# A change to a kernel

A Trainium2 kernel in raw Bass. Each change is traced through the code before it is run; then its result is given, and at the end why.

## The inputs

From the reference program:

~~~python
kernel_name = 'mk_decoder_postln_d1_seqx_r2_33f22c'
~~~

The reference program's inputs, by name, type and shape:

~~~text
x: float32 [8, 100, 512]
ctx_1024: float32 [8, 722, 512]
L0_attn_key: float32 [1024, 4, 512]
L0_attn_value: float32 [1024, 4, 512]
L0_attn_u_w: float32 [1024, 512]
L0_attn_u_b: float32 [1024]
L0_attn_v_w: float32 [1024, 512]
L0_attn_v_b: float32 [1024]
L0_attn_o_w: float32 [512, 1024]
L0_attn_o_b: float32 [512]
L0_attn_pos: float32 [8, 1023]
L0_attn_zero: float32 [8, 1]
L0_attn_neg: float32 [8, 1023]
L0_xattn_Wq: float32 [512, 512]
L0_xattn_bq: float32 [512]
L0_xattn_Wk: float32 [512, 512]
L0_xattn_bk: float32 [512]
L0_xattn_Wv: float32 [512, 512]
L0_xattn_bv: float32 [512]
L0_xattn_Wo: float32 [512, 512]
L0_xattn_bo: float32 [512]
L0_ffn_W1: float32 [8, 2048, 512]
L0_ffn_W2: float32 [8, 512, 2048]
L0_ffn_Wr: float32 [8, 512]
~~~

## The kernel

This version passes the check below. Parts that the changes do not touch are left out, as marked.

~~~python
from collections import namedtuple
import numpy as np
import concourse.bass as bass
from concourse import mybir
F32 = mybir.dt.float32
F32R = mybir.dt.float32r
I32 = mybir.dt.int32
ALU = mybir.AluOpType
ACT = mybir.ActivationFunctionType
AX = mybir.AxisListType.X
P = 128
N, L, D = 8, 100, 512
T = N * L
HT = T // 2
KD = D // P
TILES = -(-T // P)
# ... lines 17 to 24 left out
E, DFF = 8, 2048
CAPS = (240, 240, 240, 240, 240, 184, 152, 128)
CMAX = CAPS[0]
CT = -(-CMAX // P)
CE = CAPS[1]
LATE = (2, 5, 3, 7, 4, 6)
FINAL = len(LATE) - 1
CF = CAPS[LATE[FINAL]]
MAX_OVER = 7
POS1 = MAX_OVER + 1
# ... lines 35 to 40 stand in the diff
HF = CF // 2
AHEAD = 3
NPICK = 9
RING = 4
# ... lines 45 to 47 left out
WO_FROM = 3
WARM = 5
WARM_LAST = 5
WARM_RANK = 9
WARM_SLOT = 3
WARM_FILL = 8
# ... lines 54 to 60 stand in the diff
FIRST = 12
ORDER = [(1, 0), (1, 1), (2, 0), (1, 2), (2, 1), (1, 3), (2, 2), (2, 3)]
PER = len(ORDER)
EXTRA = 2
FIRST_LOOP = FIRST + PER - 1
TURN = [(1, 0), (2, 3), (1, 1), (2, 0), (1, 2), (2, 1), (1, 3), (2, 2)]
LATE_PIECES = len(LATE) * PER + 1
assert FIRST % RING == 0 and PER % RING == 0
Late = namedtuple("Late", "n")
def rows(t):
    return min(P, T - t * P)
# ... lines 72 to 78 stand in the diff
            offset = top[0]
            top[0] += -(-int(np.prod(shape[1:])) * 4 // 32) * 32
        return nc.alloc_sbuf_tensor_at(name, list(shape), dt, offset=offset)
    FEAT = KD * T * 4
# ... lines 83 to 109 left out
    moe_top = [region_a]
    def sb_moe(name, shape, dt=F32):
        o = moe_top[0]
        moe_top[0] += int(np.prod(shape[1:])) * 4
        assert moe_top[0] <= region_c
        return sb(name, shape, dt, o)
    xg = sb_moe("xg", [P, CT, D])
    xg_cat = sb_moe("xg_cat", [P, KD, 2, CMAX], F32R)
# ... lines 118 to 123 stand in the diff
    final_lo = sb("final_lo", [P, 2, D], F32R, region_a)
    pick_buf = [sb_moe(f"pick{i}", [P, D]) for i in range(4)]
    x2_hi = sb("x2_hi", [P, TILES, D], F32R, region_a + FEAT)
    x2_lo = sb("x2_lo", [P, TILES, D], F32R, region_a + FEAT + TILES * D * 4)
    slot0 = sb("slot0", [P, TILES, CMAX], F32R, region_a + FEAT + 2 * TILES * D * 4)
    assert region_a + FEAT + (2 * D + CMAX) * TILES * 4 <= region_c
# ... lines 130 to 136 left out
    ident = sb("ident", [P, P])
# ... lines 138 to 140 left out
    before = sb("before", [P, P])
# ... lines 142 to 144 left out
    zeros = sb("zeros", [P, D])
# ... lines 146 to 173 left out
    slots = sb("slots", [P, CMAX])
    n_over_blocks = sb("n_over_blocks", [P, 1], I32)
    row1 = sb("row1", [P, TILES], I32)
    row2 = sb("row2", [P, TILES], I32)
    gate1 = sb("gate1", [P, TILES])
    gate2 = sb("gate2", [P, TILES])
    gate_f = sb("gate_f", [P, TILES])
# ... lines 181 to 186 stand in the diff
        o = router_top[0]
        router_top[0] += -(-int(np.prod(shape[1:])) * 4 // 32) * 32
        assert router_top[0] <= region_c + 2 * FEAT
        return sb(name, shape, dt, o)
    S3 = [P, TILES, E]
    logits = sb_router("logits", S3)
    lg_exp = sb_router("lg_exp", S3)
# ... lines 194 to 212 left out
    which = sb_router("which", [P, E, E])
# ... lines 214 to 217 left out
    n_over = sb_router("n_over", [P, E])
    over_sum = sb_router("over_sum", [P, E, E])
    over_end = sb_router("over_end", [P, E])
    jump = sb_router("jump", [P, E])
    past = sb_router("past", [P, POS1, E])
    of_over = sb_router("of_over", [P, POS1])
    at1 = sb_router("at1", [P, TILES])
# ... lines 225 to 230 stand in the diff
    holders = sb("holders", [P, TILES, CF], F32, holders_at)
    bank = nc.alloc_psum_tensor("bank", [P, 8, 512], F32)
    def sem(name):
        return nc.alloc_semaphore(name)
# ... lines 235 to 269 left out
    g1_mm, cross_out, h_sum = early_late("g1_mm"), early_late("cross_out"), early_late("h_sum")
    h_act, h_split_hi, h_split = early_late("h_act"), early_late("h_split_hi"), early_late("h_split")
    g2_mm, y_read, y_out = early_late("g2_mm"), early_late("y_read"), early_late("y_out")
    filled, loop_turned, early_out = sem("filled"), sem("loop_turned"), sem("early_out")
# ... lines 274 to 280 stand in the diff
    out_ready = sem("out_ready")
    out_ready_pool = sem("out_ready_pool")
    dve_step = sem("dve_step")
    V_ORDER = [0, 4, 5, 6, 1, 2, 3]
    X_PARTS = [(slice(0, 2), slice(0, HT)), (slice(2, KD), slice(0, HT)), (slice(0, KD), slice(HT, T))]
# ... lines 286 to 296 left out
        which, q = ORDER[i - FIRST]
# ... lines 298 to 300 left out
    def after(g):
        return Late(g.n + 1) if isinstance(g, Late) else g + 1
    def cap(g):
        return CAPS[LATE[g.n]] if isinstance(g, Late) else CE
    def parts(c):
        n = -(-c // P)
        return [(s, s * c // n, c // n) for s in range(n)]
    def signal(pair, g, shift=0):
        return pair[1] if isinstance(g, Late) and g.n >= shift else pair[0]
# ... lines 310 to 314 left out
    def piece_slot(g, j):
        return (FIRST + ORDER.index(TURN[j])) % RING if is_first(g) else (FIRST_LOOP + j) % RING
# ... lines 317 to 323 left out
    def piece_loaded(g, j):
        slot = piece_slot(g, j)
# ... lines 326 to 329 left out
        which, q = TURN[(j - 1) % PER]
# ... lines 331 to 337 left out
    def rows_out(n):
        return 16 * sum(len(parts(CAPS[LATE[m - 1]] if m else CE)) for m in range(n + 1))
# ... lines 340 to 342 left out
    with nc.Block() as block:
        @block.sync
        def _(sp):
            def load_piece(i):
                if i >= RING:
                    sp.wait_ge(w_lo, i - RING + 1)
                src = pieces[i] if i < FIRST else ffn_pieces[i - FIRST]
                sp.dma_start(raw[i % RING][:], src).then_inc(w_in[i % RING], 16)
            def load_x(c):
                ks, cols = X_PARTS[c]
                sp.dma_start(x_f[:, ks, cols], x_feat[:, ks, cols]).then_inc(xt_in[c], 16)
            load_x(0)
            sp.dma_start(raw[0][:, 0:1024], pieces[V0][:, 0:1024]).then_inc(v0_in, 16)
            load_x(1)
            sp.dma_start(raw[0][:, 1024:2048], pieces[V0][:, 1024:2048]).then_inc(w_in[0], 16)
            load_x(2)
            sp.dma_start(x[:, 0:FULL, :], x_tok[0:FULL * P].rearrange("(t p) d -> p t d", p=P)).then_inc(x_in, 16)
            sp.dma_start(x[0:LAST, FULL, :], x_tok[FULL * P:T]).then_inc(x_in, 16)
            load_piece(U0)
            sp.dma_start(v_bias[:], v_b.partition_broadcast(P)).then_inc(small_in, 16)
            sp.dma_start(ub_col[:], u_b).then_inc(small_in, 16)
            sp.dma_start(taps[:], mix_taps).then_inc(small_in, 16)
            sp.dma_start(bq_col[:], bq).then_inc(small_in, 16)
            sp.dma_start(bk_col[:], bk).then_inc(small_in, 16)
            sp.dma_start(wr[:], router_w).then_inc(small_in, 16)
            load_piece(U1)
            load_piece(V1)
            sp.dma_start(o_bias[:], o_b.partition_broadcast(P)).then_inc(o_bias_in, 16)
            load_piece(O0)
            sp.wait_ge(zero_set, 1)
            for r0 in range(0, ROWS, P):
                sp.dma_start(routed[r0:r0 + P], zeros[:]).then_inc(zeroed, 16)
# ... lines 375 to 377 left out
            sp.wait_ge(v_biased, 2 * TILES)
            sp.dma_start(att_bias[:], bv_bo.partition_broadcast(P)).then_inc(bias2_in, 16)
            for i in range(CTX1, FIRST):
                load_piece(i)
            def load_first(q):
                i = FIRST + q
                sp.wait_ge(w_lo, i - RING + 1)
                sp.dma_start(raw[i % RING][:], ffn_pieces[q]).then_inc(w_in[i % RING], 16)
            def source(j, mine, behind):
                which, q = TURN[j]
                expert = behind if (which, q) == (2, 3) else mine
                at = ORDER.index((which, q))
                if expert is None:
                    return ffn_pieces[at]
                return ffn_pieces[bass.ds(expert * PER + at, 1)].rearrange("a p n -> (a p) n")
            def load_ahead(g, j, from_):
                slot = piece_slot(g, j)
                sp.wait_ge(*piece_count(w_lo, w_lo_late, g, j - RING, blocks))
                sp.dma_start(raw[slot][:], from_).then_inc((w_in_late if isinstance(g, Late) else w_in)[slot], 16)
            def expert_at(pos):
                at = of_block[0:1, pos:pos + 1] if isinstance(pos, int) else of_block[0:1, bass.ds(pos, 1)]
# ... lines 399 to 405 stand in the diff
                load_first(q)
            sp.wait_ge(blocks_ready, 1)
            blocks = sp.value_load(n_over_blocks[0:1, 0:1], min_val=0, max_val=MAX_OVER) + 2
# ... lines 409 to 411 left out
            with sp.Fori(1, blocks) as g:
# ... lines 413 to 428 left out
            for t in range(TILES):
                if t in ON_POOL:
                    sp.wait_ge(out_ready_pool, ON_POOL.index(t) + 1)
                else:
                    sp.wait_ge(out_ready, t + 1 - sum(u < t for u in ON_POOL))
                sp.dma_start(out[t * P:t * P + rows(t)], x[0:rows(t), t, :]).then_inc(out_done, 16)
            sp.wait_ge(out_done, 16 * TILES)
        @block.gpsimd
        def _(pool):
            pool.memset(ident[:], 0.0).then_inc(consts, 1)
# ... lines 439 to 461 left out
            pool.memset(zeros[:], 0.0).then_inc(zero_set, 1)
# ... lines 463 to 465 left out
            for s in range(E):
                pool.memset(sizes[:, 0, :, s:s + 1], float(CAPS[s])).then_inc(consts, 1)
                pool.memset(sizes[:, 1, :, s:s + 1], float(OFF[s])).then_inc(consts, 1)
            pool.wait_ge(o_bias_in, 16)
            pool.tensor_scalar(o_bias[:], o_bias[:], 0.5, None, ALU.mult).then_inc(half_bias, 1)
# ... lines 471 to 473 left out
            for t in range(TILES):
                a = x[0:rows(t), t, :]
                pool.tensor_tensor(a, a, o_bias[0:rows(t)], ALU.add).then_inc(res1, 1)
            pool.wait_ge(bias2_in, 16)
            pool.wait_ge(x1t_mm, TILES)
            for r, ts in ((P, slice(0, FULL)), (LAST, slice(FULL, TILES))):
                a = x[0:r, ts, :]
                pool.tensor_tensor(a, a, bc(att_bias[0:r, 1:2, :], a.shape), ALU.add).then_inc(res2, 1)
            for n in range(N):
                for r in range(2):
                    pool.wait_ge(s_max, 2 * n + r + 1)
                    s = heads8(probs, n, r)
                    pool.tensor_tensor(s, s, bc(row_max[:, n % 2, 8 * r:8 * r + 8].unsqueeze(2), [L, 8, L]),
                                       ALU.subtract).then_inc(s_sub, 1)
# ... lines 488 to 499 left out
            for t in range(TILES):
                for to in (row1, row2):
                    pool.indirect_dma_start(
                        out=routed, out_offset=bass.IndirectOffsetOnAxis(ap=to[0:rows(t), t:t + 1], axis=0),
                        in_=x[0:rows(t), t, :], in_offset=None).then_inc(scattered, 16)
            pool.wait_ge(scattered, 32 * TILES)
            def gather(g):
# ... lines 507 to 510 left out
                for s, r0, r in parts(cap(g)):
                    at = LATE_ROW[g.n] if isinstance(g, Late) else position(g, blocks) * CE
                    pool.dma_start(xg[0:r, s, :], routed[bass.ds(at + r0, r)]).then_inc(signal(xg_in, g, 1), 16)
# ... lines 514 to 516 left out
            with pool.Fori(1, blocks) as g:
                gather(g + 1)
            for n in range(1, len(LATE)):
                gather(Late(n))
# ... lines 521 to 535 stand in the diff
                pool.tensor_scalar(a, a, less_mean[0:rows(t), t:t + 1], rstd3[0:rows(t), t:t + 1], ALU.add, ALU.mult)\
                    .then_inc(out_ready_pool, 1)
        @block.scalar
        def _(act):
            def split_hi(i):
# ... lines 541 to 543 left out
                act.activation(whi[i % RING][:], raw[i % RING][:], ACT.Copy).then_inc(w_hi, 1)
            def x_hi(c):
                ks, cols = X_PARTS[c]
                act.wait_ge(xt_in[c], 16)
                act.activation(xf_hi[:, ks, cols], x_f[:, ks, cols], ACT.Copy).then_inc(xf_hi_done, 1)
# ... lines 549 to 562 left out
            act.activation(whi[0][:, 0:1024], raw[0][:, 0:1024], ACT.Copy).then_inc(v0_hi, 1)
            x_hi(1)
            act.wait_ge(w_in[0], 16)
            act.activation(whi[0][:, 1024:2048], raw[0][:, 1024:2048], ACT.Copy).then_inc(w_hi, 1)
# ... lines 567 to 611 left out
            def kq(i):
# ... lines 613 to 615 left out
                to, frm = k_feat[:, j, hf * HT:(hf + 1) * HT], bank[:, 6 + i % 2, 0:HT]
                if c:
                    to = q_feat[:, j, :].rearrange("p (n l) -> p n l", n=N)[:, :, hf * L // 2:(hf + 1) * L // 2]
# ... lines 619 to 621 left out
            for i in range(8):
                kq(i)
                if i < TILES:
                    r = rows(i)
                    act.wait_ge(x1t_mm, i + 1)
                    act.activation(x1_hi[:, :, i * P:i * P + r],
                                   bank[:, 4 + i % 2, :].rearrange("p (k c) -> p k c", k=KD)[:, :, 0:r],
                                   ACT.Copy).then_inc(x1t_hi, 1)
# ... lines 630 to 638 left out
            def turned(n, r):
# ... lines 640 to 643 left out
                act.activation(probs_t[:, n % 2, r, :].rearrange("s (j c) -> s j c", j=2),
                               bank[0:L, b:b + 2, 0:G4 * L], ACT.Copy).then_inc(pt_done, 1)
# ... lines 646 to 672 left out
            def x2_out_of_psum(t):
                r = rows(t)
                act.wait_ge(x2t_mm, t + 1)
                act.activation(x2_feat[:, :, t * P:t * P + r],
                               bank[:, 4 + t % 2, :].rearrange("p (k c) -> p k c", k=KD)[:, :, 0:r],
                               ACT.Copy).then_inc(x2t_done, 1)
# ... lines 679 to 683 left out
            def x2_high(t):
                act.activation(x2_hi[0:rows(t), t, :], x[0:rows(t), t, :], ACT.Copy).then_inc(x2_hi_done, 1)
# ... lines 686 to 703 left out
            def xg_halves(g):
                for b in range(2):
                    act.wait_ge(*counted(xgt_mm, g, 2, b + 1, blocks, 1))
                    act.activation(xg_cat[:, 2 * b:2 * b + 2, 0, 0:cap(g)],
                                   bank[:, 6 + b, 0:2 * cap(g)].rearrange("p (k c) -> p k c", k=2), ACT.Copy)\
                       .then_inc(signal(xgt_hi, g, 1), 1)
            def cross_half(g, q, b):
                p, c = 2 * q + b, cap(g)
                act.wait_ge(*counted(g1_mm, g, 8, p + 1, blocks))
                if p >= 2 or not is_first(g):
                    act.wait_ge(*counted(h_sum, g, 8, p - 1, blocks))
                act.activation(cross[:, b, :, 0:c], bank[:, 2 * b:2 * b + 2, c:2 * c], ACT.Copy)\
                   .then_inc(signal(cross_out, g), 1)
            def hidden_silu(g, q, b):
                act.wait_ge(*counted(h_sum, g, 8, 2 * q + b + 1, blocks))
                a = hidden[:, q % 2, 2 * b:2 * b + 2, 0:cap(g)]
                act.activation(a, a, ACT.Silu).then_inc(signal(h_act, g), 1)
            def results_behind(g):
                late = isinstance(g, Late)
                n = len(parts(CAPS[LATE[g.n - 1]] if late and g.n else CE))
                read, stored = y_read[late], y_out[late]
                if late and g.n:
                    act.wait_ge(stored, rows_out(g.n - 1))
                else:
                    act.wait_ge(y_out[0], (blocks if late else g) * 32 - 16)
                act.wait_ge(*counted(g2_mm, g, 4, 0, blocks))
                act.activation(y_sb[:, 0:n, :], bank[:, 4:4 + n, :], ACT.Copy).then_inc(read, 1)
                act.wait_ge(read, g.n + 1 if late else g)
                if late:
# ... lines 733 to 740 stand in the diff
                act.activation(whi[i % RING][:], raw[i % RING][:], ACT.Copy).then_inc(w_hi, 1)
            def hi_ahead(g, j):
                if is_first(g):
                    stream_hi(FIRST + ORDER.index(TURN[j]) + AHEAD)
                    return
                slot = piece_slot(g, j + AHEAD)
                act.wait_ge(*piece_loaded(g, j + AHEAD))
                act.wait_ge(*step_behind(g, j, blocks))
                act.activation(whi[slot][:], raw[slot][:], ACT.Copy)\
                   .then_inc(w_hi_late if isinstance(g, Late) else w_hi, 1)
            def units(g, q, turn=False):
                cross_half(g, q, 0)
                hidden_silu(g, q, 0)
                cross_half(g, q, 1)
                if turn:
                    xg_halves(after(g))
                hidden_silu(g, q, 1)
            def short_units(g, q, turn=False):
# ... lines 759 to 766 left out
                act.wait_ge(*counted(g2_mm, g, 4, q - 1, blocks))
                act.activation(h_hi[:, q % 2, :, 0:c], hidden[:, q % 2, :, 0:c], ACT.Copy)\
                   .then_inc(signal(h_split_hi, g), 1)
            def share_out(part):
                act.wait_ge(share_mm, part + 1)
# ... lines 772 to 774 left out
            def block_of(g, share=None):
                hi_ahead(g, 0)
                units(g, 0)
                if not is_first(g):
                    hi_ahead(g, 1)
                    results_behind(g)
                hi_ahead(g, 2)
                units(g, 1)
                hi_ahead(g, 3)
                hi_ahead(g, 4)
                units(g, 2)
                if share is not None:
                    share_out(share)
                hi_ahead(g, 5)
                hi_ahead(g, 6)
                units(g, 3, turn=True)
                hi_ahead(g, 7)
# ... lines 792 to 804 left out
                short_units(g, 3, turn=not final)
                if not final:
                    hi_ahead(g, 7)
# ... lines 808 to 814 stand in the diff
            for n in range(FINAL):
                if n in SHORT:
                    short_block(Late(n))
# ... lines 818 to 828 stand in the diff
                act.activation(pick_buf[t][0:r, :], x[0:r, t, :], ACT.Square, bias=less_mean[0:r, t:t + 1],
                               accum_out=ssq3[0:r, t:t + 1]).then_inc(ssq_done, 1)
                act.wait_ge(ssq_done, t + 1)
                act.activation(std3_col[0:r, t:t + 1], ssq3[0:r, t:t + 1], ACT.Sqrt, scale=1.0 / D,
                               bias=eps_col[0:r, :]).then_inc(std3, 1)
        @block.vector
        def _(dve):
            steps = [0]
            def link(ins):
                steps[0] += 1
                ins.then_inc(dve_step, 1)
                dve.wait_ge(dve_step, steps[0])
            def f(ap):
                return ap.bitcast(F32)
# ... lines 843 to 851 left out
            def v_scale(g, t):
# ... lines 853 to 856 left out
                dve.scalar_tensor_tensor(v_tok[0:r, t, :], bank[0:r, v_bank(g, t), :],
                                         scale_col[0:r, t:t + 1], v_bias[0:r, g * 512:(g + 1) * 512],
                                         ALU.mult, ALU.add).then_inc(v_biased, 1)
# ... lines 860 to 867 left out
            def gate(g, j):
# ... lines 869 to 877 left out
                dve.tensor_tensor(lo[:, j, :], u_feat[:, j, :], f(hi[:, j, :]), ALU.subtract).then_inc(y_lo, 1)
# ... lines 879 to 931 left out
            def norm_apply(t, std_done, done):
# ... lines 933 to 935 left out
                dve.tensor_scalar(x[0:r, t, :], x[0:r, t, :], mv[0:r, b, 0:1], rstd[0:r, b:b + 1],
                                  ALU.subtract, ALU.mult).then_inc(done, 1)
            def norm_factors(t, std_done, applied, ready):
# ... lines 939 to 943 left out
                dve.scalar_tensor_tensor(shift[0:r, b:b + 1], mv[0:r, b, 0:1], -1.0, rstd[0:r, b:b + 1],
                                         ALU.mult, ALU.mult).then_inc(ready, 1)
# ... lines 946 to 957 left out
            for t in range(TILES):
# ... lines 959 to 962 left out
                dve.tensor_tensor(x1_lo[:, :, t * P:t * P + r],
                                  bank[:, 4 + t % 2, :].rearrange("p (k c) -> p k c", k=KD)[:, :, 0:r],
                                  f(x1_hi[:, :, t * P:t * P + r]), ALU.subtract).then_inc(x1t_lo, 1)
# ... lines 966 to 990 left out
            def attended_lo(n):
                dve.wait_ge(at_hi, n + 1)
                mine = lambda a: a[:].rearrange("p k (l n) -> p k l n", n=N)[:, :, :, n]
                dve.tensor_tensor(mine(att_lo), bank[:, 7, 0:KD * L].rearrange("p (k c) -> p k c", k=KD),
                                  f(mine(att_hi)), ALU.subtract).then_inc(at_lo, 1)
# ... lines 996 to 1043 left out
            def ranked(t0, t1):
# ... lines 1045 to 1061 left out
                dve.scalar_tensor_tensor(sel[:, ts, :], rank[:, ts, :], 1.5, bc(valid[:, ts, :], [P, n, E]),
                                         ALU.is_lt, ALU.mult).then_inc(sel_done, 1)
# ... lines 1064 to 1089 left out
            dve.tensor_tensor(t_a[:], logits[:], col(r_col), ALU.subtract).then_inc(lg_shift, 1)
# ... lines 1091 to 1106 left out
            dve.tensor_scalar(of_block[:, 0:POS1], of_over[:], float(E - 1), None, ALU.min).then_inc(blocks_ready, 1)
# ... lines 1108 to 1118 left out
            with nc.allow_low_precision("whole numbers"):
                dve.tensor_reduce(row1[:], over[:], AX, ALU.add)
                dve.tensor_reduce(row2[:], over2[:], AX, ALU.add).then_inc(rows_ready, 1)
# ... lines 1122 to 1127 left out
            link(dve.tensor_tensor(over2[:], pick2[:], prob[:], ALU.mult))
            dve.tensor_reduce(gate1[:], over[:], AX, ALU.add)
            link(dve.tensor_reduce(gate2[:], over2[:], AX, ALU.add))
            link(dve.tensor_tensor(r_col[:], gate1[:], gate2[:], ALU.add))
            link(dve.reciprocal(r_col2[:], r_col[:]))
            dve.tensor_tensor(gate1[:], gate1[:], r_col2[:], ALU.mult)
            link(dve.tensor_tensor(gate2[:], gate2[:], r_col2[:], ALU.mult))
# ... lines 1135 to 1142 stand in the diff
                dve.tensor_scalar(place_f[:], place_f[:], float(1 - ROW_F), None, ALU.add)
                dve.tensor_tensor(in1[:], in1[:], gate1[:], ALU.mult)
                link(dve.tensor_tensor(in2[:], in2[:], gate2[:], ALU.mult))
                link(dve.tensor_tensor(gate_f[:], in1[:], in2[:], ALU.add))
# ... lines 1147 to 1151 left out
            def lo_ahead(g, j):
                if is_first(g):
                    stream_lo(FIRST + ORDER.index(TURN[j]) + AHEAD)
                    return
                slot = piece_slot(g, j + AHEAD)
                dve.wait_ge(*piece_count(w_hi, w_hi_late, g, j + AHEAD, blocks))
                dve.tensor_tensor(wlo[slot][:], raw[slot][:], f(whi[slot][:]), ALU.subtract)\
                   .then_inc(w_lo_late if isinstance(g, Late) else w_lo, 1)
            def xg_halves(g):
                c = cap(g)
                for b in range(2):
                    dve.wait_ge(*counted(xgt_hi, g, 2, b + 1, blocks, 1))
                    dve.tensor_tensor(xg_cat[:, 2 * b:2 * b + 2, 1, 0:c],
                                      bank[:, 6 + b, 0:2 * c].rearrange("p (k c) -> p k c", k=2),
                                      f(xg_cat[:, 2 * b:2 * b + 2, 0, 0:c]), ALU.subtract)\
                       .then_inc(signal(xgt_lo, g, 1), 1)
            def hidden_sum(g, q, b):
                c = cap(g)
                dve.wait_ge(*counted(cross_out, g, 8, 2 * q + b + 1, blocks))
                dve.tensor_tensor(hidden[:, q % 2, 2 * b:2 * b + 2, 0:c], bank[:, 2 * b:2 * b + 2, 0:c],
                                  cross[:, b, :, 0:c], ALU.add).then_inc(signal(h_sum, g), 1)
            def hidden_halves(g, q):
                half, c = q % 2, cap(g)
                dve.wait_ge(*counted(h_act, g, 8, 2 * q + 2, blocks))
                if q >= 2 or not is_first(g):
                    dve.wait_ge(*counted(g2_mm, g, 4, q - 1, blocks))
                dve.tensor_copy(h_hi[:, half, :, 0:c], hidden[:, half, :, 0:c]).then_inc(signal(h_split_hi, g), 1)
                dve.wait_ge(*counted(h_split_hi, g, 4, q + 1, blocks))
                dve.tensor_tensor(h_lo[:, half, :, 0:c], hidden[:, half, :, 0:c], f(h_hi[:, half, :, 0:c]),
                                  ALU.subtract).then_inc(signal(h_split, g), 1)
            def units(g, q, turn=False):
                hidden_sum(g, q, 0)
                hidden_sum(g, q, 1)
                if turn:
                    xg_halves(after(g))
# ... lines 1187 to 1199 stand in the diff
                last.then_inc(holders_done, 1)
            def block_of(g, extra=None):
                lo_ahead(g, 0)
                units(g, 0)
                if not is_first(g):
                    lo_ahead(g, 1)
                lo_ahead(g, 2)
                units(g, 1)
                lo_ahead(g, 3)
                if extra:
                    extra()
                lo_ahead(g, 4)
                units(g, 2)
                lo_ahead(g, 5)
                lo_ahead(g, 6)
                units(g, 3, turn=True)
                lo_ahead(g, 7)
# ... lines 1217 to 1219 left out
            def short_low(g, q):
                half, c = q % 2, cap(g)
                dve.wait_ge(*counted(h_split_hi, g, 4, q + 1, blocks))
                dve.tensor_tensor(h_lo[:, half, :, 0:c], hidden[:, half, :, 0:c], f(h_hi[:, half, :, 0:c]),
                                  ALU.subtract).then_inc(signal(h_split, g), 1)
            def short_block(g):
# ... lines 1226 to 1232 left out
                lo_ahead(g, 3)
                short_sums(g, 2)
                lo_ahead(g, 4)
                short_low(g, 2)
                lo_ahead(g, 5)
                short_sums(g, 3)
                xg_halves(after(g))
# ... lines 1240 to 1264 stand in the diff
            block_of(0, where_final)
            blocks = dve.value_load(n_over_blocks[0:1, 0:1], min_val=0, max_val=MAX_OVER) + 2
            with dve.Fori(1, blocks) as g:
                block_of(g)
# ... lines 1269 to 1281 stand in the diff
                return steps[0]
            def added_final(t):
                r = rows(t)
                dve.wait_ge(add_mm, t + 1)
                return step(dve.scalar_tensor_tensor(x[0:r, t, :], bank[0:r, OUT_BANK[t], :], gate_f[0:r, t:t + 1],
                                                     x[0:r, t, :], ALU.mult, ALU.add, accum_out=sum3[0:r, t:t + 1]))
            def mean_taken(t, added):
                r = rows(t)
                dve.wait_ge(dve_step, added)
                dve.tensor_scalar(less_mean[0:r, t:t + 1], sum3[0:r, t:t + 1], -1.0 / D, None, ALU.mult).then_inc(mean3, 1)
# ... lines 1292 to 1313 left out
        def _(pe):
            def wh(i, sub=512):
                return (whi[i % RING][:, 0:KD * sub].rearrange("p (k n) -> p k n", k=KD),
                        wlo[i % RING][:, 0:KD * sub].rearrange("p (k n) -> p k n", k=KD))
# ... lines 1318 to 1559 left out
            for t in range(TILES):
# ... lines 1561 to 1564 left out
                w_h, w_l = wh(WO)
# ... lines 1566 to 1595 left out
            def through_w1(g, q):
                j = TURN.index((1, q))
                slot = piece_slot(g, j)
# ... lines 1599 to 1602 left out
                w_h, w_l = wh(slot)
                for ft in range(4):
                    p = 2 * q + ft // 2
                    if ft % 2 == 0 and (p >= 2 or not is_first(g)):
                        pe.wait_ge(*counted(h_sum, g, 8, p - 1, blocks))
                    o = bank[:, 2 * (p % 2) + ft % 2, 0:2 * c]
                    def w_low(k):
                        pe.matmul(o[:, 0:c], w_l[:, k, ft * P:(ft + 1) * P], xg_cat[:, k, 0, 0:c],
                                  start=False, stop=False)
# ... lines 1612 to 1620 left out
                    if ft % 2:
                        mm.then_inc(signal(g1_mm, g), 1)
            def through_w2(g, q, slot, c):
                w = wh(slot)
                for s, r0, r in parts(c):
                    for ft in range(4):
                        mm = mm3(bank[0:r, 4 + s, :], [a[:, q % 2, ft, r0:r0 + r] for a in (h_hi, h_lo)],
                                 [a[:, ft, :] for a in w], q == 0 and ft == 0, q == 3 and ft == 3)
                return mm
            def own_w2(g, q):
                j = TURN.index((2, q))
                pe.wait_ge(*piece_count(w_lo, w_lo_late, g, j, blocks))
                pe.wait_ge(*counted(h_split, g, 4, q + 1, blocks))
                if q == 0 and is_first(g):
# ... lines 1635 to 1641 stand in the diff
                pe.wait_ge(*counted(h_split, g, 4, 0, blocks))
                through_w2(g, 3, piece_slot(g, 1), c).then_inc(signal(g2_mm, g, 1), 1)
            def select_block0():
                c = cap(0)
# ... lines 1646 to 1656 left out
            def turn_rows(g):
# ... lines 1658 to 1662 left out
                for b in range(2):
                    pe.wait_ge(*counted(xgt_lo, g, 2, b - 1, blocks, 1))
                    for k in range(2 * b, 2 * b + 2):
                        for s, r0, r in parts(c):
                            at = (k % 2) * c + r0
                            mm = pe.transpose(bank[:, 6 + b, at:at + r], xg[0:r, s, k * P:(k + 1) * P],
                                              ident[0:r, 0:r])
                    mm.then_inc(signal(xgt_mm, g, 1), 1)
            def share_turned(part):
                pe.wait_ge(holders_done, 1)
                k = HF
                for t in range(TILES):
                    r, at = rows(t), t % 4 * P
                    mm = pe.transpose(bank[0:k, 6 + t // 4, at:at + r], holders[0:r, t, part * k:part * k + k],
                                      ident[0:r, 0:r])
                mm.then_inc(share_mm, 1)
            def block_of(g, share=None, final=False):
                through_w1(g, 0)
                if not is_first(g):
                    last_w2_behind(g)
                through_w1(g, 1)
                own_w2(g, 0)
                if share is not None:
                    share_turned(share)
                through_w1(g, 2)
                own_w2(g, 1)
                through_w1(g, 3)
                if not final:
                    if share is not None:
                        pe.wait_ge(share_out_done, share + 1)
                    turn_rows(after(g))
                own_w2(g, 2)
            select_block0()
            block_of(0)
            blocks = pe.value_load(n_over_blocks[0:1, 0:1], min_val=0, max_val=MAX_OVER) + 2
            with pe.Fori(1, blocks) as g:
                block_of(g)
            for n in range(len(LATE)):
# ... lines 1701 to 1729 stand in the diff
           L0_xattn_Wk, L0_xattn_bk, L0_xattn_Wv, L0_xattn_bv, L0_xattn_Wo, L0_xattn_bo, L0_ffn_W1,
           L0_ffn_W2, L0_ffn_Wr):
    import concourse.bacc as bacc
    from concourse.bass_utils import run_bass_kernel_spmd
# ... lines 1734 to 1770 left out
~~~

## The check

Each version is built for the chip and then run in the instruction-level simulator with its race detector on. The run must end, and the outputs must be finite and agree with the reference within bounds. A version can fail by a data race, a semaphore race, a deadlock, NaN or inf, wrong values, a read of memory that it has not written, or a refusal by the build. The simulator fills memory that was never written with NaN and refuses most reads of bytes that still belong to an earlier tile. The race detector takes semaphore waits and drains, with what follows from them, as order. Queue order serves between TensorE's matmuls and transposes, except in the row-tile case below; on another engine it does not order a compute instruction's write after an earlier compute instruction's read, whatever the distance. It also counts as data races, when nothing orders them, two engines on one PSUM bank and 32-partition quadrant, reads included; two matmuls from different row tiles of one tiling mode into one bank and quadrant; and two Pool instructions in which different Q7 cores both read or both write the same 16 partitions, the cores being counted from each operand's start partition. A wait on an engine's compute instruction covers its earlier compute instructions. Most reads of SBUF or PSUM bytes last written under another tensor's name are refused, padding included.

## Change 1, to the kernel above

~~~diff
--- before.py
+++ after.py
@@ -35,6 +35,8 @@
 STEPS_OVER = -(-(T - min(CAPS)) // CE)
 LATE_ROW = [(POS1 + 1) * CE + sum(CAPS[s] for s in LATE[:n]) for n in range(len(LATE))]
 ROW_F = LATE_ROW[FINAL]
+ROW_L = LATE_ROW[FINAL - 1]
+CL = CAPS[LATE[FINAL - 1]]
 OFF = [0, POS1 * CE] + [LATE_ROW[LATE.index(s)] for s in range(2, E)]
 assert POS1 * CE % P == 0
 ROWS = -(-(ROW_F + CF) // P) * P
@@ -54,7 +56,7 @@
 WARM_DRAIN = 4
 SHARE_IN = (2, 4)
 SHORT = (3,)
-OUT_BANK = (0, 1, 2, 3, 6, 7, 4)
+OUT_BANK = (4, 5, 6, 7, 0, 1, 2)
 ON_POOL = (0, 2, 4)
 MASKED = -1e30
 V0, U0, U1, V1, O0, O1, WK, CTX0, CTX1, WQ, WV, WO = range(12)
@@ -72,7 +74,8 @@
 def decoder_layer(nc, x_tok, x_feat, pieces, ffn_pieces, u_b, v_b, o_b, mix_taps, bq, bk, bv_bo,
                   router_w, out):
     routed = nc.dram_tensor("routed", (ROWS, D), F32, kind="Internal").ap()
-    expert_out = nc.dram_tensor("expert_out", (ROW_F + 1, D), F32, kind="Internal").ap()
+    expert_out = nc.dram_tensor("expert_out", (ROW_L + 1, D), F32, kind="Internal").ap()
+    late_out = nc.dram_tensor("late_out", (CL + 1, D), F32, kind="Internal").ap()
     top = [-(-nc.sbuf_base // 64) * 64]
     def sb(name, shape, dt=F32, offset=None):
         if offset is None:
@@ -118,6 +121,10 @@
     hidden = sb_moe("hidden", [P, 2, 4, CMAX])
     h_hi = sb_moe("h_hi", [P, 2, 4, CMAX], F32R)
     h_lo = sb_moe("h_lo", [P, 2, 4, CMAX], F32R)
+    h_cat = sb("h_cat", [P, 2, 2, 4, CMAX], F32R, moe_top[0] - 2 * 2 * 4 * CMAX * 4)
+    y_feat = sb("y_feat", [P, KD, CF], F32, moe_top[0] - 3 * 2 * 4 * CMAX * 4)
+    y_cross = sb("y_cross", [P, KD, CF], F32, moe_top[0])
+    assert KD * CF <= 4 * CMAX
     cross = sb_moe("cross", [P, 2, 2, CMAX])
     y_sb = sb_moe("y_sb", [P, CT, D])
     final_hi = sb("final_hi", [P, 2, D], F32R, moe_top[0] - 4 * CT * D)
@@ -181,6 +188,8 @@
     place_f = sb("place_f", [P, TILES])
     from1 = sb("from1", [P, TILES], I32)
     from2 = sb("from2", [P, TILES], I32)
+    from_l = sb("from_l", [P, TILES], I32)
+    gate_l = sb("gate_l", [P, TILES])
     assert top[0] <= nc.sbuf_usable_end, top[0]
     router_top = [region_c]
     def sb_router(name, shape, dt=F32):
@@ -225,6 +234,10 @@
     at2 = sb_router("at2", [P, TILES])
     in1 = sb_router("in1", [P, TILES])
     in2 = sb_router("in2", [P, TILES])
+    late1 = sb_router("late1", [P, TILES])
+    late2 = sb_router("late2", [P, TILES])
+    past1 = sb_router("past1", [P, TILES])
+    past2 = sb_router("past2", [P, TILES])
     share_t = sb_router("share_t", [P, 2, T], F32R)
     holders_at = router_top[0]
     pick_buf += [sb_router(f"pick{i}", [P, D]) for i in range(4, NPICK)]
@@ -274,7 +287,9 @@
     holders_done, share_mm, share_out_done = sem("holders_done"), sem("share_mm"), sem("share_out_done")
     share_done, final_read, final_split, add_mm = (sem(s) for s in
                                                    ("share_done", "final_read", "final_split", "add_mm"))
-    pick_in = [[sem(f"pick_in{t}_{c}") for c in range(2)] for t in range(TILES)]
+    yt_mm, yt_crossed, yt_done, final_turned = (sem(s) for s in ("yt_mm", "yt_crossed", "yt_done", "final_turned"))
+    pick_in = [sem(f"pick_in{i}") for i in range(NPICK)]
+    PICKS = [(t, c) for t in range(TILES) for c in range(2)] + [(t, 2) for t in range(TILES)]
     norm2 = sem("norm2")
     mean3, ssq_done, std3, rstd3_done, out_done = (sem(s) for s in
                                                    ("mean3", "ssq_done", "std3", "rstd3_done", "out_done"))
@@ -399,7 +414,8 @@
                 return sp.value_load(at, min_val=0, max_val=E - 1)
             for q in range(EXTRA):
                 load_first(q)
-            sp.dma_start(expert_out[ROW_F:ROW_F + 1], zeros[0:1, :]).then_inc(y_out[0], 16)
+            sp.dma_start(expert_out[ROW_L:ROW_L + 1], zeros[0:1, :]).then_inc(y_out[0], 16)
+            sp.dma_start(late_out[CL:CL + 1], zeros[0:1, :]).then_inc(filled, 16)
             for r0 in range(0, POS1 * CE, P):
                 sp.dma_start(expert_out[r0:r0 + P], zeros[:]).then_inc(filled, 16)
             for q in range(EXTRA, PER - 1):
@@ -521,15 +537,17 @@
             pool.wait_ge(y_out[0], blocks * 32 - 16)
             pool.sem_inc(early_out, 1)
             pool.wait_ge(early_out, 1)
-            pool.wait_ge(y_out[1], rows_out(FINAL))
-            for i in range(2 * TILES):
-                t, c = divmod(i, 2)
+            pool.wait_ge(y_out[1], rows_out(FINAL - 1))
+            for i, (t, c) in enumerate(PICKS):
+                if i == 2 * TILES:
+                    pool.wait_ge(y_out[1], rows_out(FINAL))
+                    pool.wait_ge(filled, POS1 * CE // P * 16 + 16)
                 if i >= NPICK:
                     pool.wait_ge(share_done, i - NPICK + 1)
                 pool.indirect_dma_start(
-                    out=pick_buf[i % NPICK][0:rows(t), :], out_offset=None, in_=expert_out,
-                    in_offset=bass.IndirectOffsetOnAxis(ap=(from2 if c else from1)[0:rows(t), t:t + 1], axis=0))\
-                    .then_inc(pick_in[t][c], 16)
+                    out=pick_buf[i % NPICK][0:rows(t), :], out_offset=None, in_=late_out if c == 2 else expert_out,
+                    in_offset=bass.IndirectOffsetOnAxis(ap=(from1, from2, from_l)[c][0:rows(t), t:t + 1], axis=0))\
+                    .then_inc(pick_in[i % NPICK], 16)
             for t in ON_POOL:
                 a = x[0:rows(t), t, :]
                 pool.wait_ge(rstd3_done, t + 1)
@@ -733,8 +751,9 @@
                     at = LATE_ROW[g.n - 1] if g.n else POS1 * CE
                 else:
                     at = (position(g, blocks) - 1) * CE
+                to, at = (late_out, 0) if late and g.n == FINAL else (expert_out, at)
                 for s, r0, r in parts(CAPS[LATE[g.n - 1]] if late and g.n else CE):
-                    act.dma_start(expert_out[bass.ds(at + r0, r)], y_sb[0:r, s, :]).then_inc(stored, 16)
+                    act.dma_start(to[bass.ds(at + r0, r)], y_sb[0:r, s, :]).then_inc(stored, 16)
             def stream_hi(i):
                 act.wait_ge(w_in[i % RING], 16 * (i // RING + 1))
                 act.wait_ge(*released(i - RING))
@@ -808,7 +827,7 @@
             xg_halves(0)
             stream_hi(FIRST + 2)
             block_of(0)
-            act.wait_ge(filled, POS1 * CE // P * 16)
+            act.wait_ge(filled, POS1 * CE // P * 16 + 16)
             blocks = act.value_load(n_over_blocks[0:1, 0:1], min_val=0, max_val=MAX_OVER) + 2
             with act.Fori(1, blocks) as g:
                 block_of(g)
@@ -818,11 +837,19 @@
                 else:
                     block_of(Late(n), SHARE_IN.index(n) if n in SHARE_IN else None)
             short_block(Late(FINAL), final=True)
-            for s, r0, r in parts(CF):
-                if s == 0:
-                    act.wait_ge(g2_mm[1], 4 * len(LATE))
+            def final_high(j):
+                act.wait_ge(final_turned, j + 1)
+                if j == 0:
                     act.wait_ge(y_out[1], rows_out(FINAL))
-                act.activation(final_hi[0:r, s, :], bank[0:r, 4 + s, :], ACT.Copy).then_inc(final_read, 1)
+                b = 2 * (j % 2)
+                act.activation(final_hi[0:HF, :, j * P:(j + 1) * P], bank[0:HF, b:b + 2, 0:P], ACT.Copy).then_inc(final_read, 1)
+            act.wait_ge(h_sum[1], 8 * len(LATE))
+            for j in range(KD):
+                act.wait_ge(yt_mm, j + 1)
+                act.activation(y_cross[:, j, :], bank[:, 4 + j, CF:2 * CF], ACT.Copy).then_inc(yt_crossed, 1)
+                if j:
+                    final_high(j - 1)
+            final_high(KD - 1)
             for t in range(TILES):
                 r = rows(t)
                 act.wait_ge(mean3, t + 1)
@@ -1135,8 +1162,8 @@
             def where_final():
                 dve.tensor_copy(at1[:], row1[:])
                 link(dve.tensor_copy(at2[:], row2[:]))
-                dve.tensor_scalar(from1[:], at1[:], float(ROW_F), None, ALU.min)
-                dve.tensor_scalar(from2[:], at2[:], float(ROW_F), None, ALU.min)
+                dve.tensor_scalar(from1[:], at1[:], float(ROW_L), None, ALU.min)
+                dve.tensor_scalar(from2[:], at2[:], float(ROW_L), None, ALU.min)
                 dve.tensor_tensor(in1[:], at1[:], at2[:], ALU.is_gt)
                 dve.tensor_tensor(in2[:], at2[:], at1[:], ALU.is_gt)
                 link(dve.tensor_tensor(place_f[:], at1[:], at2[:], ALU.max))
@@ -1187,13 +1214,27 @@
                 hidden_halves(g, q)
             def add_shares(i0, i1):
                 for i in range(i0, i1):
-                    t, c = divmod(i, 2)
+                    t, c = PICKS[i]
                     r = rows(t)
-                    dve.wait_ge(pick_in[t][c], 16)
+                    dve.wait_ge(pick_in[i % NPICK], 16 * (i // NPICK + 1))
                     if c:
                         dve.wait_ge(share_done, i)
-                    dve.scalar_tensor_tensor(x[0:r, t, :], pick_buf[i % NPICK][0:r, :], (gate2 if c else gate1)[0:r, t:t + 1],
+                    dve.scalar_tensor_tensor(x[0:r, t, :], pick_buf[i % NPICK][0:r, :],
+                                             (gate1, gate2, gate_l)[c][0:r, t:t + 1],
                                              x[0:r, t, :], ALU.mult, ALU.add).then_inc(share_done, 1)
+            def where_late():
+                for at, late, past in ((at1, late1, past1), (at2, late2, past2)):
+                    dve.tensor_scalar(late[:], at[:], float(ROW_L), None, ALU.is_ge)
+                    dve.tensor_scalar(past[:], at[:], float(ROW_F), None, ALU.is_lt)
+                link(dve.memset(gate_l[:], 0.0))
+                dve.tensor_tensor(late1[:], late1[:], past1[:], ALU.mult)
+                link(dve.tensor_tensor(late2[:], late2[:], past2[:], ALU.mult))
+                dve.scalar_tensor_tensor(past1[:], at1[:], float(ROW_L + CL), late1[:], ALU.subtract, ALU.mult)
+                dve.scalar_tensor_tensor(past2[:], at2[:], float(ROW_L + CL), late2[:], ALU.subtract, ALU.mult)
+                dve.tensor_tensor(late1[:], late1[:], gate1[:], ALU.mult)
+                link(dve.tensor_tensor(late2[:], late2[:], gate2[:], ALU.mult))
+                dve.scalar_tensor_tensor(from_l[:], past1[:], float(CL), past2[:], ALU.add, ALU.add)
+                link(dve.tensor_tensor(gate_l[:], late1[:], late2[:], ALU.add))
             def final_holders():
                 for t in range(TILES):
                     last = dve.tensor_scalar(holders[:, t, :], slots[:, 0:CF], place_f[:, t:t + 1], None, ALU.is_equal)
@@ -1240,25 +1281,69 @@
                 lo_ahead(g, 6)
                 short_low(g, 3)
                 lo_ahead(g, 7)
+            def gathering_block(g):
+                lo_ahead(g, 0)
+                units(g, 0)
+                lo_ahead(g, 1)
+                lo_ahead(g, 2)
+                units(g, 1)
+                lo_ahead(g, 3)
+                lo_ahead(g, 4)
+                hidden_sum(g, 2, 0)
+                add_shares(0, 1)
+                hidden_sum(g, 2, 1)
+                add_shares(1, 2)
+                hidden_halves(g, 2)
+                lo_ahead(g, 5)
+                lo_ahead(g, 6)
+                hidden_sum(g, 3, 0)
+                add_shares(2, 3)
+                hidden_sum(g, 3, 1)
+                xg_halves(after(g))
+                hidden_halves(g, 3)
+                lo_ahead(g, 7)
+                add_shares(3, 5)
+            def feat_sum(j):
+                dve.wait_ge(yt_crossed, j + 1)
+                dve.tensor_tensor(y_feat[:, j, :], bank[:, 4 + j, 0:CF], y_cross[:, j, :], ALU.add).then_inc(yt_done, 1)
+            def final_low(j):
+                b = 2 * (j % 2)
+                dve.wait_ge(final_read, j + 1)
+                dve.tensor_tensor(final_lo[0:HF, :, j * P:(j + 1) * P], bank[0:HF, b:b + 2, 0:P],
+                                  f(final_hi[0:HF, :, j * P:(j + 1) * P]), ALU.subtract).then_inc(final_split, 1)
             def final_block(g):
                 lo_ahead(g, 0)
+                add_shares(5, 6)
                 short_sums(g, 0)
+                add_shares(6, 8)
                 short_low(g, 0)
                 lo_ahead(g, 1)
+                add_shares(8, 10)
                 short_sums(g, 1)
                 lo_ahead(g, 2)
                 short_low(g, 1)
+                add_shares(10, 12)
                 lo_ahead(g, 3)
-                add_shares(0, 2)
+                add_shares(12, 14)
                 short_sums(g, 2)
                 lo_ahead(g, 4)
                 short_low(g, 2)
                 lo_ahead(g, 5)
-                add_shares(2, 6)
+                add_shares(14, 16)
                 short_sums(g, 3)
-                add_shares(6, 8)
+                add_shares(16, 17)
                 short_low(g, 3)
-                add_shares(8, 2 * TILES)
+                add_shares(17, 19)
+                feat_sum(0)
+                add_shares(19, 20)
+                feat_sum(1)
+                final_low(0)
+                feat_sum(2)
+                final_low(1)
+                add_shares(20, 21)
+                feat_sum(3)
+                final_low(2)
+                final_low(3)
             dve.wait_ge(w_lo, FIRST + 2)
             xg_halves(0)
             stream_lo(FIRST + 2)
@@ -1269,13 +1354,11 @@
             for n in range(FINAL):
                 if n in SHORT:
                     short_block(Late(n))
+                elif n == FINAL - 1:
+                    gathering_block(Late(n))
                 else:
-                    block_of(Late(n), final_holders if n == 0 else None)
+                    block_of(Late(n), {0: final_holders, 1: where_late}.get(n))
             final_block(Late(FINAL))
-            for s, r0, r in parts(CF):
-                dve.wait_ge(final_read, s + 1)
-                dve.tensor_tensor(final_lo[0:r, s, :], bank[0:r, 4 + s, :], f(final_hi[0:r, s, :]), ALU.subtract)\
-                   .then_inc(final_split, 1)
             def step(ins):
                 steps[0] += 1
                 ins.then_inc(dve_step, 1)
@@ -1635,7 +1718,42 @@
                     pe.wait_ge(rows_ready, 1)
                 elif q == 0:
                     pe.wait_ge(y_read[isinstance(g, Late)], g.n + 1 if isinstance(g, Late) else g)
-                through_w2(g, q, piece_slot(g, j), cap(g)).then_inc(signal(g2_mm, g), 1)
+                if isinstance(g, Late) and g.n == FINAL:
+                    feat_w2(q, piece_slot(g, j), CF).then_inc(g2_mm[1], 1)
+                else:
+                    through_w2(g, q, piece_slot(g, j), cap(g)).then_inc(signal(g2_mm, g), 1)
+            def feat_w2(q, slot, c):
+                w_h, w_l = wh(slot)
+                for j in range(KD):
+                    o = bank[:, 4 + j, 0:2 * c]
+                    dj = slice(j * P, (j + 1) * P)
+                    def w_low(ft):
+                        pe.matmul(o[:, 0:c], w_l[:, ft, dj], h_hi[:, q % 2, ft, 0:c], start=False, stop=False)
+                    for ft in range(4):
+                        last = ft == 3
+                        if last:
+                            w_low(ft)
+                        mm = pe.matmul(o.rearrange("p (x c) -> p x c", x=2), w_h[:, ft, dj],
+                                       h_cat[:, :, q % 2, ft, 0:c], start=(q == 0 and ft == 0), stop=(q == 3 and last))
+                        if not last:
+                            w_low(ft)
+                    if q == 3:
+                        mm.then_inc(yt_mm, 1)
+                        if j:
+                            feat_turned(j - 1)
+                if q == 3:
+                    feat_turned(KD - 1)
+                return mm
+            def feat_turned(j):
+                b = 2 * (j % 2)
+                if j == 0:
+                    pe.wait_ge(h_sum[1], 8 * len(LATE))
+                if j >= 2:
+                    pe.wait_ge(final_split, j - 1)
+                pe.wait_ge(yt_done, j + 1)
+                for s, r0, r in parts(CF):
+                    mm = pe.transpose(bank[0:r, b + s, 0:P], y_feat[:, j, r0:r0 + r], ident[:])
+                mm.then_inc(final_turned, 1)
             def last_w2_behind(g):
                 c = CAPS[LATE[g.n - 1]] if isinstance(g, Late) and g.n else CE
                 pe.wait_ge(*piece_count(w_lo, w_lo_late, g, 1, blocks))
@@ -1701,29 +1819,23 @@
                 block_of(Late(n), SHARE_IN.index(n) if n in SHARE_IN else None, n == FINAL)
             pe.wait_ge(w_lo_late, LATE_PIECES - AHEAD)
             pe.wait_ge(h_split[1], 4 * len(LATE))
-            through_w2(Late(FINAL), 3, piece_slot(Late(FINAL), PER), CF).then_inc(g2_mm[1], 1)
+            feat_w2(3, piece_slot(Late(FINAL), PER), CF)
             def add_final(t, a, s, first, last):
                 r = rows(t)
                 k = HF
                 return pe.matmul(bank[0:r, OUT_BANK[t], :], share_t[0:k, s, t * P:t * P + r], a[0:k, s, :],
                                  start=first, stop=last)
-            pe.wait_ge(h_sum[1], 8 * len(LATE))
-            pe.wait_ge(final_read, 1)
+            pe.wait_ge(yt_done, KD)
+            pe.wait_ge(final_read, KD)
             for t in range(2):
                 add_final(t, final_hi, 0, True, False)
-            pe.wait_ge(final_read, 2)
-            for t in range(2):
                 add_final(t, final_hi, 1, False, False)
-            pe.wait_ge(final_split, 1)
-            add_final(0, final_lo, 0, False, False)
+            pe.wait_ge(final_split, KD)
             for t in range(TILES):
-                if t == 0:
-                    pe.wait_ge(final_split, 2)
-                elif t >= 2:
+                if t >= 2:
                     add_final(t, final_hi, 0, True, False)
                     add_final(t, final_hi, 1, False, False)
-                if t:
-                    add_final(t, final_lo, 0, False, False)
+                add_final(t, final_lo, 0, False, False)
                 add_final(t, final_lo, 1, False, True).then_inc(add_mm, 1)
 def kernel(x, ctx_1024, L0_attn_key, L0_attn_value, L0_attn_u_w, L0_attn_u_b, L0_attn_v_w, L0_attn_v_b,
            L0_attn_o_w, L0_attn_o_b, L0_attn_pos, L0_attn_zero, L0_attn_neg, L0_xattn_Wq, L0_xattn_bq,
~~~

### Trace

1. Hunks in order.
 - Constants ROW_L and CL; OUT_BANK changed.
 - DRAM `expert_out` is cut to ROW_L+1 rows, and `late_out` is new.
 - Aliases h_cat, y_feat and y_cross over hidden/h_hi/h_lo/cross.
 - from_l, gate_l, late1/2 and past1/2 are added; the four last shift `holders_at`.
 - Semaphores yt_mm, yt_crossed, yt_done and final_turned; `pick_in` becomes nine; PICKS has 21 entries.
 - SP zeroes row CL of late_out on `filled`.
 - Pool picks start at `rows_out(FINAL - 1)`.
 - ACT stores Late(5)'s "behind" rows to late_out; the filled wait is +16; final_high replaces the old final copy.
 - DVE: min with ROW_L, where_late, gathering_block, feat_sum, final_low, and shares spread over the blocks.
 - PE: feat_w2, feat_turned, and a new tail.

2. Numbers. T=800, TILES=7, CF=152, HF=76. LATE_ROW = 2160, 2400, 2584, 2824, 2952, 3192. So ROW_L=2952, CL=240 and ROW_F=3192=ROW_L+CL. A clipped row equals ROW_L, the zeroed row. For a late row at1, past1=(at1-3192) and from_l=at1-3192+240=at1-2952, in 0..239; with neither late it is 240, the zero row. The index arithmetic holds, and gate_l is then 0.

3. Do the filled counts balance? 15 chunks and one new row give 16*16=256; POS1*CE//P*16+16=256 on ACT and Pool. They balance. y_out[0] keeps its single zero-row increment.

4. Does the Pool wait on 144 race with later increments? rows_out(4)=16*(2+2+2+2+1)=144 and rows_out(5)=176. Late(5)'s stores are issued after `act.wait_ge(stored, rows_out(g.n - 1))`, so at 144 every increment seen is an old one. Those stores go to late_out, so early gathers from expert_out do not meet them. This closes.

5. Do shared pick semaphores mix DMAs? Pick i+9 waits for share_done ≥ i+1, which DVE gives after waiting on pick i. i=0 waits 16, i=9 waits 32 and i=18 waits 48. The add_shares calls cover 0-5 in gathering_block, then 5,6,8,10,12,14,16,17,19,20,21: all 21, in order. For c=1 or 2 `dve.wait_ge(share_done, i)` orders the previous write of x.

6. Does the earlier start find all pick buffers free? Picks 0..8 wait on no share_done. pick0-3 are allocated after y_sb, and no other printed name sits there. pick4-8 come from `pick_buf += [sb_router(...)]`, right after `holders_at = router_top[0]`, and `holders = sb("holders", [P, TILES, CF], F32, holders_at)` takes the same start. holders occupies 7*152*4=4256 bytes; pick4 is bytes 0..2047, pick5 2048..4095, and pick6 begins at 4096. All three overlap it.

7. Who still reads holders? SHARE_IN=(2,4), so PE runs share_turned(1) in block Late(4), reading `holders[0:r, t, part * k:part * k + k]`. For t=0 that is bytes 304..607, inside pick4. PE order in Late(4): through_w1(0), last_w2_behind, through_w1(1), own_w2(0), share_turned(1).

8. When does Pool write pick4? The old wait was rows_out(5)=176, reached by stores in block Late(5). Those follow a y_sb copy that waits on g2_mm from PE's last_w2_behind in Late(5), issued after share_turned(1); that ordered them. The new wait is 144, reached by results_behind(Late(4)). ACT runs that after units(g,0), needing only last_w2_behind of Late(4), which PE issues before share_turned(1). So the indirect DMA into pick4 may run while PE is in through_w1(1) or own_w2(0).

9. Could another wait close it? Before the picks Pool waits on y_out[0], early_out and y_out[1] ≥ 144. Its gather(Late(5)) refills xg; some wait lines there are left out, but xg's last use before that refill is turn_rows(Late(4)), run by PE in block Late(3), and gather's contents need nothing of share_turned(1). For i=4 `if i >= NPICK` is false. Neither share_mm ≥ 2 nor share_out_done ≥ 2 appears before the picks. The overlap stays unordered: a PE read of holders against a DMA write of pick4, on any schedule. If the DMA lands first, PE would find the bytes overwritten.

10. h_cat: who writes it? It starts at moe_top minus 15360 bytes, just where h_hi and h_lo (7680 each) lie, so [:,0] is h_hi and [:,1] h_lo. The writers are `h_hi[:, q % 2, ...]` and `h_lo[...]`; feat_w2 reads `h_cat[:, :, q % 2, ft, 0:c]`, and no printed line writes under the name h_cat. By the check's rule, that read is refused. It occurs in own_w2 of Late(5), a block later than step 7.

11. y_feat and y_cross: y_feat covers hidden's first 2432 bytes, all in half 0 (3840 bytes); q=3 uses half 1. The h_split waits put the half-0 readers behind. y_cross covers part of cross; `act.wait_ge(h_sum[1], 8 * len(LATE))` frees it. Each is written under its own name before it is read.

12. PSUM. feat_w2 writes banks 4..7, 304 columns ≤ 512. Bank 4+j is read by ACT after yt_mm j+1 and by DVE after yt_crossed j+1. Its start at q=0, ft=0 writes columns 0:2c, so the later w_low at columns 0:c accumulates properly. Banks 6 and 7 were last used by Late(5)'s xg turning and share 1; PE's waits on xgt_lo in through_w1 are among left-out lines, so this is not decided here. feat_turned uses banks 0..3: j≥2 waits final_split j-1, and ACT reads b before DVE by final_read. The tail waits yt_done 4, final_read 4 and final_split 4, so it reuses banks 4,5,6,7,0,1,2 cleanly.

13. Deadlock check of the tail: PE gives yt_mm 1 and 2, then feat_turned(0) needs yt_done 1. DVE's feat_sum(0) comes after add_shares(17,19), which need late_out gathers behind rows_out(5); Late(5)'s ACT stores supply these without the tail. final_low(0) follows final_high(0) after yt_crossed 2, available. No cycle.

14. Weighing. Two faults stand. The first met is in block Late(4): the pick4-6 gathers were moved ahead of the share_turned(1) read of holders in the same bytes, with no wait between them, whichever lands first. The second, h_cat read under a name never written, follows in Late(5). If the race report came only after execution, the name refusal could appear first. By the order of execution the data race is expected first.

Verdict before the run: it fails with a data race (chance of passing: 4 in 100).

### Result

The version failed with a data race.

~~~text
RaceCondition: Single-core race (core 0)
WRITE(pick4_196) without proper synchronization with prior op READ(holders_201) which is PE instruction #2972, but this WRITE is only synchronized with PE instructions through #2915. The current op is SDMA packets on SWDGE queue 0 (qPoolDynamic) engines 0,1,2,3,4,5,6,7,8,9,10,11,12,13,14,15 (#31 on engine 0).
Prior Instruction I-7143 :  PE Matmult wait:S[holders_done]>=1 out=[dt.float32@bank_set+3072:[[4096, 76], [1, 128]]] in=[dt.float32@ident_106_set:[[128, 128], [1, 128]], dt.float32@holders_201_set+76:[[1064, 128], [1, 76]]] start_tensor_calc=True stop_tensor_calc=True is_transpose=True tile_size=(128, 128) tile_position=(0, 0) 
Current Instruction I-1209 :  PL DMACopy out=[dt.float32@pick4_196_set:[[512, 128], [1, 512]]] in=[dt.float32@expert_out_set:[[512, 2953], [1, 512]], dt.int32@from1_151_set+2:[[7, 128], [1, 1]], R[Pool_last_index_1207]] queue=qPoolDynamic mode=Copy oob_is_err=True cce_op=AluOpType.bypass single_packet=False ant_dge_precooked=False  update:S[pick_in4]+=16
~~~

## Trying a fix

Steps 6 to 9 found this: `pick4` is written while PE #2972 reads `holders`, and Pool's waits cover PE only through #2915. Pick 4 needs `share_mm` at 2. The patch also gives step 10's `h_cat` one name and orders `late1`'s overwrite in `where_late` after its read.

~~~diff
--- before.py
+++ after.py
@@ -120,7 +120,6 @@
     xg_cat = sb_moe("xg_cat", [P, KD, 2, CMAX], F32R)
     hidden = sb_moe("hidden", [P, 2, 4, CMAX])
-    h_hi = sb_moe("h_hi", [P, 2, 4, CMAX], F32R)
-    h_lo = sb_moe("h_lo", [P, 2, 4, CMAX], F32R)
-    h_cat = sb("h_cat", [P, 2, 2, 4, CMAX], F32R, moe_top[0] - 2 * 2 * 4 * CMAX * 4)
+    h_cat = sb_moe("h_cat", [P, 2, 2, 4, CMAX], F32R)
+    h_hi, h_lo = h_cat[:, 0, :, :, :], h_cat[:, 1, :, :, :]
     y_feat = sb("y_feat", [P, KD, CF], F32, moe_top[0] - 3 * 2 * 4 * CMAX * 4)
     y_cross = sb("y_cross", [P, KD, CF], F32, moe_top[0])
@@ -543,4 +542,6 @@
                     pool.wait_ge(y_out[1], rows_out(FINAL))
                     pool.wait_ge(filled, POS1 * CE // P * 16 + 16)
+                if i == 4:
+                    pool.wait_ge(share_mm, len(SHARE_IN))
                 if i >= NPICK:
                     pool.wait_ge(share_done, i - NPICK + 1)
@@ -1231,5 +1232,5 @@
                 link(dve.tensor_tensor(late2[:], late2[:], past2[:], ALU.mult))
                 dve.scalar_tensor_tensor(past1[:], at1[:], float(ROW_L + CL), late1[:], ALU.subtract, ALU.mult)
-                dve.scalar_tensor_tensor(past2[:], at2[:], float(ROW_L + CL), late2[:], ALU.subtract, ALU.mult)
+                link(dve.scalar_tensor_tensor(past2[:], at2[:], float(ROW_L + CL), late2[:], ALU.subtract, ALU.mult))
                 dve.tensor_tensor(late1[:], late1[:], gate1[:], ALU.mult)
                 link(dve.tensor_tensor(late2[:], late2[:], gate2[:], ALU.mult))
~~~

PE gives the second `share_mm` before `through_w1` of q=2 in Late(4) and needs no pick for it, so no cycle arises, and picks 4 to 8 all follow it. The space total stays: `h_cat` takes the same 15360 bytes, with the halves as views of it. The risk lies in left-out lines that use `h_hi` or `h_lo` in a way a view does not serve, and in the tail, which the first run never reached. Chance of passing: 77 in 100.

The patched version passed the check.

The run confirms that the wait at `i == 4`, the single `h_cat` name and the `link` on `past2` suffice together; the patched version was not run on a chip. The wait cures the race and gives up only the overlap of picks 4 to 8 with the second share transpose and what precedes it. The `link` on `past2` follows the check's rule, but the first run passed Late(1) without a report on `late1`, so its need is not proven. No hunk was run alone.

## Why change 1 failed

The check's rule decides: a DMA write must be ordered, by waits or drains and what follows from them, after a compute instruction's last read of the same bytes, whatever the tensor names. Before the change the stores behind 176 gave that order. The Trainium skill's DMA page says DMA engines do not wait on semaphores, only the issuing sequencer does. A chip could therefore transpose gathered rows in place of `holders`: harm, depending on timing (not run).

The trace in hindsight. Steps 6 to 8 decided it.

Step 6 is false in one phrase: "no other printed name sits there". From `region_a`, `slot0` spans 12800 + 2·14336 = 41472 to 48192 bytes, and pick0 starts at 42752, so `slot0` overlays pick0, pick1 and part of pick2. By its name it serves block 0's selection, likely long over by then; its reads are left out.

Recounted and right: 256, 144, 176, 4256, bytes 304 to 607.

Steps 9 and 12 leaned on left-out wait lines; the message settles step 9, and the patched version's pass found no fault in the banks of step 12.

Step 10's second fault, `h_cat` read under a name nobody wrote, was not reached in the failing version. The patched version lacks it: `h_hi` and `h_lo` are views of `h_cat`. No step names the overwrites of `late1` and `late2` in `where_late` after their reads, which the patch orders with its `link`.

To carry over. When a gather's wait is lowered so that it starts earlier, list every buffer it fills that shares bytes with another tensor, and check that the lower count, or another wait before the gather, still follows that tensor's last read or write.
